# A change to a kernel

A Trainium2 kernel in raw Bass. Each change is traced through the code before it is run; then its result is given, and at the end why.

## The inputs

From the reference program:

~~~python
kernel_name = 'mk_sandwich_d1_jaxref_r4_7a4c79'
_drawn_inputs = setup_inputs
def setup_inputs(seed: int=0):
    np.random.seed(seed)
    _w = jnp.asarray
    def _L0_attn_setup():
        import jax, jax.numpy as jnp
        import numpy as np
        B, N, D = (8, 256, 256)
        H = 16
        HD = D // H
        key = jax.random.key(seed)
        ks = jax.random.split(key, 5)
        s = 0.02
        return {'x': jax.random.normal(ks[0], (B, N, D), dtype=jnp.float32), 'w_attn': jax.random.normal(ks[1], (D, 3 * D), dtype=jnp.float32) * s, 'b_attn': jnp.zeros((3 * D,), dtype=jnp.float32), 'w_proj': jax.random.normal(ks[2], (D, D), dtype=jnp.float32) * s, 'b_proj': jnp.zeros((D,), dtype=jnp.float32)}
    _L0_attn_in = _L0_attn_setup()
    def _L0_ffn_setup():
        import jax, jax.numpy as jnp
        import numpy as np
        D_IN, D_HID = (256, 1024)
        def _ternary(key, shape):
            return jax.random.randint(key, shape, -1, 2).astype(jnp.float32)
        def _tlin(x, w, s):
            return jnp.einsum('bsi,oi->bso', x, w) * s
        key = jax.random.key(seed)
        ks = jax.random.split(key, 12)
        inv = lambda fan: 1.0 / np.sqrt(fan).astype(np.float32)
        return {'x': jax.random.normal(ks[0], (4, 512, D_IN), dtype=jnp.float32), 'w1_w': _ternary(ks[1], (D_HID, D_IN)), 'w1_s': jax.random.uniform(ks[2], (D_HID,), dtype=jnp.float32) * inv(D_IN), 'w2_w': _ternary(ks[3], (D_HID, D_IN)), 'w2_s': jax.random.uniform(ks[4], (D_HID,), dtype=jnp.float32) * inv(D_IN), 'h1_w': _ternary(ks[5], (D_HID, D_HID)), 'h1_s': jax.random.uniform(ks[6], (D_HID,), dtype=jnp.float32) * inv(D_HID), 'h2_w': _ternary(ks[7], (D_HID, D_HID)), 'h2_s': jax.random.uniform(ks[8], (D_HID,), dtype=jnp.float32) * inv(D_HID), 'w3_w': _ternary(ks[9], (D_IN, D_HID)), 'w3_s': jax.random.uniform(ks[10], (D_IN,), dtype=jnp.float32) * inv(D_HID)}
    _L0_ffn_in = _L0_ffn_setup()
    _d = {'L0_attn_x': _L0_attn_in['x'], 'L0_attn_w_attn': _L0_attn_in['w_attn'], 'L0_attn_b_attn': _L0_attn_in['b_attn'], 'L0_attn_w_proj': _L0_attn_in['w_proj'], 'L0_attn_b_proj': _L0_attn_in['b_proj'], 'L0_ffn_w1_w': _L0_ffn_in['w1_w'], 'L0_ffn_w1_s': _L0_ffn_in['w1_s'], 'L0_ffn_w2_w': _L0_ffn_in['w2_w'], 'L0_ffn_w2_s': _L0_ffn_in['w2_s'], 'L0_ffn_h1_w': _L0_ffn_in['h1_w'], 'L0_ffn_h1_s': _L0_ffn_in['h1_s'], 'L0_ffn_h2_w': _L0_ffn_in['h2_w'], 'L0_ffn_h2_s': _L0_ffn_in['h2_s'], 'L0_ffn_w3_w': _L0_ffn_in['w3_w'], 'L0_ffn_w3_s': _L0_ffn_in['w3_s']}
    _x0 = _d['L0_attn_x']
    _d['L0_attn_x'] = jax.random.normal(jax.random.fold_in(jax.random.key(seed), 1), (1, 4096, 256), dtype=_x0.dtype)
    del _x0
    return _d
def setup_inputs(seed=0):
    import zlib
    import numpy as np
    out = dict(_drawn_inputs(seed))
    spreads = {'L0_attn_b_attn': (0.0, 0.1), 'L0_attn_b_proj': (0.0, 0.1)}
    factors = {}
    for name, (base, spread) in spreads.items():
        noise = np.random.default_rng([zlib.crc32(name.encode()), seed]).standard_normal(out[name].shape)
        drawn = base * np.exp(spread * noise) if base else spread * noise
        out[name] = jnp.asarray(drawn.astype(out[name].dtype))
    for name, factor in factors.items():
        out[name] = (out[name] * factor).astype(out[name].dtype)
    return out
~~~

## The kernel

This version passes the check below. Parts that the changes do not touch are left out, as marked.

~~~python
from contextlib import ExitStack
import concourse.bass as bass
from concourse import mybir
F32 = mybir.dt.float32
BF = mybir.dt.bfloat16
FR = mybir.dt.float32r
I32 = mybir.dt.int32
ALU = mybir.AluOpType
ACT = mybir.ActivationFunctionType
AX = mybir.AxisListType
T = 4096
D = 256
H = 16
HD = 16
F = 1024
CW = 512
NC = T // CW
GH = 4
NG = H // GH
SLOTS = 4
PBN = 8
LSTEP = 3
ORDERS = [[0, 1, 2, 3, 4, 5, 6, 7], [6, 0, 7, 1, 5, 2, 4, 3],
          [3, 4, 2, 5, 1, 7, 0, 6], [7, 6, 5, 4, 3, 2, 1, 0]]
LEAD = 6.0
LEAD_END = 9.0
RING = 7
OUB = 7
PAHEAD = 4
MARGIN = 5
FIRST = -18
TURN = 2
TURN_STEPS = 1.0
TURN_LEAD = 3.4
TURN_FIRST = 2.6
NEG = -1.0e30
EPS = 1e-5
KPART = [0, 0, 1]
QPART = [0, 1, 0]
ROWS = 48
UNITS = [(g, c) for g in range(NG) for c in ORDERS[g]]
NU = len(UNITS)
LENGTH = [4 * c + 4 for _, c in UNITS]
BEGIN = [sum(LENGTH[:u]) for u in range(NU + 1)]
STEPS = BEGIN[NU]
PIECES = [2 * GH * (c + 1) for _, c in UNITS]
PBEGIN = [sum(PIECES[:u]) for u in range(NU + 1)]
MASKED = [2 * sum(k >= 4 * c for _, c in UNITS[:u] for k in range(4 * c + 4)) for u in range(NU)]
ORDER = list(range(NC - 1, -1, -1))
AHEAD_CALLS, CHUNK_CALLS = 21, 7
FEATURES = (0, 2, 1, 3)
PLACE = {f: n for n, f in enumerate(FEATURES)}
SPLIT_FROM = 84
SPLIT_AHEAD = 6
BACK_CALL = 66
FLAG_BEHIND = 3
CHUNK_TIME = 10.0
class Lane:
    def __init__(self, e):
        self.e = e
        self.seen = {}
    def wait_ge(self, sem, value):
        if self.seen.get(sem.name, 0) < value:
            self.e.wait_ge(sem, value)
            self.seen[sem.name] = value
def weight(c, qt, k):
    return 1.0 if k < c else 0.15 + 0.85 * (qt + 1) / 4
def chunk_ends():
    return [FIRST * 3 / 2, FIRST, FIRST / 2] + [BEGIN[c - 1] - 7 - PAHEAD for c in range(3, NC)]
def full_steps(t):
    found = min(t, BEGIN[NC])
    for u in range(1, NC):
        found -= min(max(t - (BEGIN[u + 1] - 4), 0), 4)
    return found
# ... lines 75 to 79 left out
    def to_clock(t):
        i = min(max(int(t // 1), 0), len(clock) - 2)
        return clock[i] + (t - i) * (clock[i + 1] - clock[i])
    def to_step(v):
        i = sum(x <= v for x in clock[1:-1])
        return i + (v - clock[i]) / (clock[i + 1] - clock[i])
# ... lines 86 to 91 left out
    def work(u):
        return done[PBEGIN[u] - PBEGIN[NC]]
# ... lines 94 to 148 left out
DUE = row_max_times()
def row_times():
    found = []
    for u in range(NU):
        n = PBEGIN[u + 1]
        at = DUE[n - 1]
        if u == 0:
            at += TURN_FIRST
        elif u >= NC:
            at = max(at, min(at + (TURN_STEPS if u < NU - 3 else 2 * TURN_STEPS),
                             BEGIN[u] - TURN_LEAD))
        else:
            while (n < min(PBEGIN[u + 1] + TURN, PBEGIN[NU])
                   and DUE[n] < BEGIN[u] - TURN_LEAD):
                at = DUE[n]
                n += 1
        found.append(at)
    return found
ROW_TIMES = row_times()
def beats():
    due = DUE
    ends = chunk_ends()
    chunk = called = queued = turned = 0
    at = -40
    turns, loads, unloaded = [], [], []
    def advance(upto):
        nonlocal chunk, called, queued, turned, at
        said = ""
        t = min(at, upto)
        while True:
            while chunk < NC:
# ... lines 180 to 200 left out
            t = min(t + 0.1, upto)
        at = t
        turns.append(said)
    step = 0
# ... lines 205 to 216 left out
def stages():
    for f in FEATURES:
        yield "qk", f
    yield "v", 0
    yield "v", 2
def inputs(turned, projected):
    yield from turned(0)
    for c in range(NC):
        ahead = turned(c + 1) if c + 1 < NC else iter(())
        parts = projected(c)
        for _ in range(CHUNK_CALLS):
            for _ in range(3):
                next(ahead, None)
            next(parts, None)
            yield
def build(nc, x, w_attn, b_attn, b_qk, w_proj, b_proj, w1t, w1_s, w2t, w2_s, h1t, h1_s, h2t, h2_s,
          w3t, w3_s, ident, out):
    scr = nc.dram_tensor("qk_parts", (2, 2 * D, T), F32, kind="Internal").ap()
    mscr = nc.dram_tensor("row_max", (NG * NC, 2, GH * CW), F32, kind="Internal").ap()
    oscr = nc.dram_tensor("attn_out", (D, T), F32, kind="Internal").ap()
    dscr = nc.dram_tensor("attn_den", (NC, H, CW), F32, kind="Internal").ap()
    rscr = nc.dram_tensor("attn_rec", (NC, H, CW), F32, kind="Internal").ap()
    h2hi = nc.dram_tensor("h2_hi", (F, F), F32, kind="Internal").ap()
    lows = {n: nc.dram_tensor(f"low_{n}", shape, F32, kind="Internal").ap()
            for n, shape in (("w1", (D, F)), ("w2", (D, F)), ("h1", (F, F)), ("h2", (F, F)),
                             ("w3", (F, D)))}
    ctx = ExitStack()
    with ctx:
        def sb(name, shape, dt=F32):
            return ctx.enter_context(nc.sbuf_tensor(name, shape, dt))
        def sem(name):
            return ctx.enter_context(nc.semaphore(name))
        base = -(-nc.sbuf_base // 32) * 32
        sb("area", [128, 18432 + 16384 + 8192 + 8704])
        def at(name, first, n, dt=F32):
            return nc.alloc_sbuf_tensor_at(name, [128, n], dt, offset=base + 4 * first)
        A0, A1, A2, A3 = 0, 18432, 18432 + 16384, 18432 + 16384 + 8192
        r4 = at("r4", A0, 18432)
        ks = at("ks", A1, 16384, FR)
        qs = at("qs", A2, 4096, FR)
        pb = at("pb", A2 + 4096, 4096)
        vals = at("V", A3, 8704)
        V = vals[:, :].rearrange("p (t h d) -> p t h d", t=T // 128, h=H)
        wres = at("wres", A0, 14336, FR)
        tail = at("tail", A0 + 14336, 3072)
        wst = at("wst", A0 + 14336 + 3072, 1024, FR)
        h2r = at("h2r", A1, 8192, FR)
        hbr = at("hbr", A1 + 8192, 8192, FR)
        har = at("har", A2, 8192, FR)
        xtr = at("xtr", A3, 4352, FR)
        late3 = at("late3", A3 + 4352, 4352)
        wlr = at("wlr", A0 + 14336 + 3072, 1024, FR)
        acc = sb("acc", [128, 44])
        accs = sb("accs", [128, 1])
        one = sb("one", [128, 1])
        flag = sb("flag", [1, 1])
        idf = sb("idf", [128, 128])
        pick_a = sb("pick_a", [128, 128], BF)
        pick_b = sb("pick_b", [128, 128], BF)
        tri = sb("tri", [128, 64], BF)
        wa = r4[:, 14336:15872].rearrange("p (k n) -> p k n", k=2)
        wa_qk = [at("wa_qk0", A0 + 17408, 512, FR), sb("wa_qk1", [128, 512], FR)]
        wa_v = [at(f"wa_v{k}", A0 + 17920 + 256 * k, 256, FR) for k in range(2)]
        wa_lo = [at(f"wa_lo{k}", A0 + 14336 + 768 * k, 768, FR) for k in range(2)]
        ba = sb("ba", [128, 4])
        bv = r4[:, 15872:16128]
# ... lines 283 to 290 left out
        ps = ctx.enter_context(nc.psum_tensor("ps", [128, 8, 512], F32))
        KS = ks[:, :].rearrange("p (b h t) -> p b h t", b=2, h=2)
        QS = qs[:, :].rearrange("p (s h t) -> p s h t", s=SLOTS, h=2)
        PB = pb[:, :].rearrange("p (n t) -> p n t", n=PBN)
        def cut(b):
            v = r4[:, 7168 * b:7168 * b + 2048]
            return (v[:, 0:1024].rearrange("p (i d) -> p i d", i=4),
                    [at(f"turned{b}{i}", A0 + 7168 * b + first, 1024, FR)[:, :].rearrange(
                        "p (k t) -> p k t", k=2) for i, first in enumerate((1024, 6144))],
                    at(f"parts{b}", A0 + 7168 * b + 2048, 4096, FR)[:, :].rearrange(
                        "p (i f t) -> p i f t", i=2, f=4))
        bufs = [cut(0), cut(1)]
        INX = [b[0] for b in bufs]
        INT = [b[1] for b in bufs]
        TP = [b[2] for b in bufs]
        OB = tail[:, 2048:3072].rearrange("p (b t) -> p b t", b=2)
# ... lines 307 to 311 left out
        WP = tail[:, 0:512].rearrange("p (k n) -> p k n", k=2)
# ... lines 313 to 317 left out
        RD = [tail[:, 800 + 64 * i:864 + 64 * i] for i in range(2)]
        STG = [tail[:, 1024 + 512 * i:1536 + 512 * i] for i in range(2)]
        LO = wst[:, 0:512]
        HI = wst[:, 512:1024]
        XX = [late3[:, 1024 * b:1024 + 1024 * b].rearrange("p (i d) -> p i d", i=4)
              for b in range(2)]
        YY = late3[:, 2048:3072].rearrange("p (i d) -> p i d", i=4)
        OT = late3[:, 3072:4096].rearrange("p (k t) -> p k t", k=2)
        ZZ = late3[:, 3072:4096].rearrange("p (i d) -> p i d", i=4)
        BP = late3[:, 4096:4352]
        DN = tail[:, 2048:3072].rearrange("p (k t) -> p k t", k=2)
        DN0 = late3[:, 1024:2048].rearrange("p (k t) -> p k t", k=2)
        SG = [tail[:, 1024 + 512 * b:1536 + 512 * b] for b in range(2)]
        XT = [[xtr[:, first + 1024 * i:first + 1024 * i + 1024].rearrange(
            "p (k t) -> p k t", k=2) for i in range(2)] for first in (2304, 0)]
        HA = [har[:, 4096 * i:4096 * i + 4096].rearrange("p (k t) -> p k t", k=8) for i in range(2)]
        HB = [hbr[:, 4096 * i:4096 * i + 4096].rearrange("p (k t) -> p k t", k=8) for i in range(2)]
        WL = wlr[:, :]
        s_id = sem("s_id")
        s_w = sem("s_w")
        s_c = sem("s_c")
        s_g = sem("s_g")
        s_ko = sem("s_ko")
        s_x = [sem("s_x0"), sem("s_x1")]
        s_bn = sem("s_bn")
        s_ag = sem("s_ag")
        s_vv = sem("s_vv")
        s_pw = sem("s_pw")
        s_xn = sem("s_xn")
        s_tr = sem("s_tr")
        s_xt = sem("s_xt")
        s_xl = sem("s_xl")
        s_ah = sem("s_ah")
        s_al = sem("s_al")
        s_qk = sem("s_qk")
        s_hi = sem("s_hi")
        s_lo = sem("s_lo")
        s_v = sem("s_v")
        s_ve = sem("s_ve")
        s_scr = [sem("s_scr0"), sem("s_scr1")]
        s_scs = [sem("s_scs0"), sem("s_scs1")]
# ... lines 359 to 411 left out
        NSC = 4 * STEPS
        NS = 44
        H2_TILES = range(24, 40)
        def st_done(u):
            return 4 * BEGIN[u + 1]
        def os_done(u):
            return 128 * (u // 2 + 1)
        def flushes(c):
            return [u for u in range(NU) if UNITS[u][1] == c]
        def split_tiles():
            n = 0
            for name, src, res in (("w1", w1t, W1), ("w2", w2t, W2), ("h1", h1t, H1),
                                   ("h2", h2t, None), ("w3", w3t, W3)):
                K, N = src.shape
                kk, nn = max(1, 512 // N), min(512, N)
                for k in range(0, K // 128, kk):
                    for j in range(0, N, nn):
                        yield n, name, src, res, kk, slice(k, k + kk), slice(j, j + nn)
                        n += 1
        def part(a, ks, js):
            return a.rearrange("(k p) n -> p k n", p=128)[:, ks, js]
        bank_of = {}
        ring_last = []
        def tensor_program(e):
# ... lines 436 to 438 left out
            def take(what, freed):
                nonlocal taken
                r = taken % RING
                taken += 1
                bank_of[what] = ps[:, r, :]
                w.wait_ge(*ring_free[r])
                ring_free[r] = freed
                return bank_of[what]
# ... lines 447 to 459 left out
            def projected(c):
                hi, lo = INT[c % 2]
                for kind, f in stages():
                    if kind == "qk":
                        w.wait_ge(s_xt, 2 * c + 2)
                        w.wait_ge(s_ah, 4)
                        bank = take(("qk", c, f), (s_hi, 4 * c + PLACE[f] + 1))
                        fs = slice(128 * f, 128 * f + 128)
                        for k in range(2):
                            e.matmul(bank, wa_qk[k][:, fs], hi[:, k, :], start=(k == 0),
# ... lines 470 to 478 left out
                    if kind == "v":
                        bank = take(("v", c, f), (s_ve, 4 * c + f + 2))
                        w.wait_ge(s_al, 4)
                        for i in (f, f + 1):
                            sums = bank[:, D * (i % 2):D * (i % 2) + D]
                            ts = slice(128 * i, 128 * i + 128)
                            for k in range(2):
                                low = wa_lo[k][:, 2 * D:3 * D]
                                e.matmul(sums, hi[:, k, ts], wa_v[k][:, :], start=(k == 0),
                                         stop=False)
                                e.matmul(sums, hi[:, k, ts], low, start=False, stop=False)
                                mm_ = e.matmul(sums, lo[:, k, ts], wa_v[k][:, :], start=False,
                                               stop=(k == 1))
                            mm_.then_inc(s_v, 1)
                    yield
            def pieces():
                n = 0
                for u, (g, c) in enumerate(UNITS):
                    for p in range(2):
                        for qt in range(4):
                            for k in range(c + 1):
                                wide = CW if k < c else 128 * (qt + 1)
                                w.wait_ge(s_ql[u % SLOTS], 96 * (u // SLOTS + 1))
                                w.wait_ge(s_kl[g], 96 * (k + 1))
                                banks = [take(("piece", n, j), (s_mx, 2 * n + j + 1))
                                         for j in range(2)]
                                for j in range(2):
                                    rows = slice(64 * j, 64 * j + ROWS)
                                    mm_ = e.matmul(
                                        banks[j][:, 0:wide],
                                        QS[rows, u % SLOTS, p, 128 * qt:128 * qt + 128],
                                        KS[rows, g % 2, p, CW * k:CW * k + wide], start=True,
                                        stop=k < c, tile_position=(64 * j, 0))
                                    if k < c:
                                        mm_.then_inc(s_ap, 1)
                                if k == c:
                                    w.wait_ge(s_c, 11)
                                    w.wait_ge(s_g, 5)
                                    for pick, first in ((pick_a, wide - 128), (pick_b, wide - 64)):
                                        for j in range(2):
                                            rows = slice(64 * j, 64 * j + 64)
                                            mm_ = e.matmul(
                                                banks[j][:, first:first + 64], pick[rows, :],
                                                tri[rows, :], start=False, stop=pick is pick_b,
                                                tile_position=(64 * j, 0))
                                            if pick is pick_b:
                                                mm_.then_inc(s_ap, 1)
                                n += 1
                                yield
            def rows():
                for v in range(NU):
                    bank = take(("rows", v), (s_ms, 3 * v + 3))
                    w.wait_ge(s_ms, 3 * v + 1)
                    e.transpose(bank[0:16, 0:128], mm[:, :], idf[:, :]).then_inc(s_mt, 1)
                    yield
            def front_a(n):
                yield
                yield
                for i in range(4):
                    w.wait_ge(s_on, 2 * n + 2)
                    w.wait_ge(s_wl, 96)
                    bank = take(("proj", n, i), (s_y, 4 * n + i + 1))
                    for k in range(2):
                        mm_ = e.matmul(bank[:, 0:D], OT[:, k, 128 * i:128 * i + 128],
                                       WP[:, k, :], start=(k == 0), stop=(k == 1))
                    mm_.then_inc(s_pj, 1)
                    yield
# ... lines 546 to 562 left out
            def parts(kt, c):
                off = 128 * max(0, kt - 4 * c)
                if kt == 0 or off >= CW // 2:
                    return None, slice(off, CW)
                return slice(off, CW // 2), slice(CW // 2, CW)
            work = {"c": inputs(turned, projected), "p": pieces(), "r": rows()}
            def beat(n):
                for kind in turns[n]:
                    next(work[kind])
# ... lines 572 to 582 left out
                        mm_ = e.transpose(bank[:, 128 * i:128 * i + 128],
                                          YY[:, i, 128 * k:128 * k + 128], idf[:, :])
                    mm_.then_inc(s_t3, 1)
            step = 0
            late = None
            for u, (g, c) in enumerate(UNITS):
                for kt in range(LENGTH[u]):
                    beat(3 * step)
                    off = 128 * max(0, kt - 4 * c)
                    for p in range(2):
                        w.wait_ge(s_ko, 128)
                        w.wait_ge(s_mr[u % SLOTS], 32 * (u // SLOTS + 1))
                        w.wait_ge(s_ql[u % SLOTS], 96 * (u // SLOTS + 1))
                        w.wait_ge(s_kl[g], 96 * (kt // 4 + 1))
                        n = 4 * step + 2 * p
                        banks = [take(("score", n + j), (s_ex, n + j + 1)) for j in range(2)]
                        for j in range(2):
                            rows = slice(64 * j, 64 * j + ROWS + 2)
                            mm_ = e.matmul(banks[j][:, off:CW],
                                           KS[rows, g % 2, p, 128 * kt:128 * kt + 128],
                                           QS[rows, u % SLOTS, p, off:CW], start=True,
                                           stop=True, tile_position=(64 * j, 0))
                            mm_.then_inc(s_sT, 1)
                        beat(3 * step + p + 1)
                        if late is not None:
                            cols = parts(late[2], UNITS[late[1]][1])[p]
                            if cols is not None:
                                values(*late, cols)
                    late = (step, u, kt)
                    step += 1
                    if u == NU - 4 and kt == 0:
                        early = early_front()
                    if u == NU - 4 and kt == FLAG_BEHIND:
                        w.wait_ge(s_fl, 1)
                        bank = take("flag", (s_fl, 3))
# ... lines 618 to 627 left out
        def tensor_late(e, general):
# ... lines 629 to 636 left out
            def take(what):
                nonlocal taken
                r = taken % 8
                taken += 1
                bank_of[what] = ps[:, r, :]
                if free8[r]:
                    w.wait_ge(*free8[r])
                return r, bank_of[what]
            def low(nk, wide):
                nonlocal lows_used
                lows_used += 1
                return WL[:, 0:nk * wide].rearrange("p (k n) -> p k n", k=nk)
            def front_b(n):
                for k in range(2):
                    w.wait_ge(s_yr, 4 * n + 4)
                    r, bank = take(("back", n, k))
                    for i in range(4):
                        mm_ = e.transpose(bank[:, 128 * i:128 * i + 128],
                                          YY[:, i, 128 * k:128 * k + 128], idf[:, :])
                    mm_.then_inc(s_t3, 1)
                    free8[r] = (s_c4, 2 * n + k + 1)
            def front_a(n):
                yield
                yield
                for i in range(4):
                    w.wait_ge(s_on, 2 * n + 2)
                    r, bank = take(("proj", n, i))
                    for k in range(2):
                        mm_ = e.matmul(bank[:, 0:D], OT[:, k, 128 * i:128 * i + 128], WP[:, k, :],
                                       start=(k == 0), stop=(k == 1))
                    mm_.then_inc(s_pj, 1)
                    free8[r] = (s_y, 4 * n + i + 1)
                    yield
            def product(what, W, m, src, nk, ready):
                r, bank = take(what)
                ms = slice(128 * m, 128 * m + 128)
                if general:
                    rest = low(nk, 128)
# ... lines 675 to 688 left out
            for n in range(NC):
# ... lines 690 to 712 left out
                for i in range(4):
                    r, bank = take(("w3", n, i))
                    isl = slice(128 * i, 128 * i + 128)
                    for k in range(8):
                        if general and k % 4 == 0:
# ... lines 718 to 731 left out
        def vector_program(e):
# ... lines 733 to 738 left out
                for i, a in enumerate(tiles):
                    e.bn_stats(stats[:, i, :], a).then_inc(s_bn, 1)
                    yield
                w.wait_ge(s_bn, 4 * n + 4)
                for i in range(4):
                    e.bn_aggr(mv[:, i, :], stats[:, i, :]).then_inc(s_ag, 1)
                yield
                w.wait_ge(s_ag, 4 * n + 4)
                e.tensor_scalar(ve[:, :], mv[:, :, 0:2].rearrange("p i c -> p c i")[:, 1, :], EPS,
                                None, ALU.add).then_inc(s_vv, 1)
                yield
                yield
            e.memset(half[:, :], -0.5).then_inc(s_c, 1)
            e.memset(one[:, :], 1.0).then_inc(s_c, 1)
            e.memset(pick_a[:, :], 0.0).then_inc(s_c, 1)
            e.memset(pick_b[:, :], 0.0).then_inc(s_c, 1)
            e.memset(ps[:, OUB, :], 0.0).then_inc(s_c, 1)
            w.wait_ge(s_id, 16)
            w.wait_ge(s_c, 4)
            for f in (0, 64):
                rows = slice(f, f + 64)
                e.tensor_copy(pick_a[rows, 0:63], idf[rows, f:f + 63]).then_inc(s_c, 1)
                e.tensor_copy(pick_b[rows, 0:64], idf[rows, f + 63:f + 64].to_broadcast(
                    [64, 64])).then_inc(s_c, 1)
                e.tensor_copy(pick_b[rows, 64:127], idf[rows, f:f + 63]).then_inc(s_c, 1)
            def statistics(c):
                w.wait_ge(s_x[c % 2], 16 * (c // 2 + 1))
                yield from norm_steps([INX[c % 2][:, i, :] for i in range(4)])
            def turned(c):
                X = INX[c % 2]
                if c == 0:
                    for _ in statistics(0):
                        pass
                for _ in range(6):
                    yield
# ... lines 774 to 798 left out
            def projected(c):
                b = c % 2
                for kind, f in stages():
                    if kind == "v":
                        for i in (f, f + 1):
                            w.wait_ge(s_v, 4 * c + f + 2)
                            w.wait_ge(s_w, 48)
                            w.wait_ge(s_g, 7)
                            e.tensor_tensor(
                                V[:, 4 * c + i, :, 0:HD],
# ... lines 809 to 811 left out
            def pieces():
                n = 0
                for u, (g, c) in enumerate(UNITS):
                    for p in range(2):
                        for qt in range(4):
                            for k in range(c + 1):
# ... lines 818 to 830 left out
                                yield
            def rows():
                for u in range(NU):
                    bank = bank_of["rows", u]
                    w.wait_ge(s_mt, u + 1)
                    if u:
# ... lines 837 to 844 left out
            def front_a(n):
                b = n % 2
                X = XX[b]
# ... lines 848 to 881 left out
            def reciprocal(n):
                b = n % 2
                w.wait_ge(s_dn[b], 16 * (n // 2 + 1))
                e.reciprocal(RD[b], RD[b]).then_inc(s_rc, 1)
# ... lines 886 to 898 left out
            def front_b(n):
                b = n % 2
                for k in range(2):
                    w.wait_ge(s_c3, 2 * n + k + 1)
                    e.tensor_tensor(XT[b][1][:, k, :], bank_of["back", n, k], XT[b][0][:, k, :],
                                    ALU.subtract).then_inc(s_c4, 1)
            work = {"c": inputs(turned, projected), "p": pieces(), "r": rows()}
            def beat(n):
                for kind in turns[n]:
                    next(work[kind])
# ... lines 909 to 926 left out
            def two_parts(bank, dst, n, j, m):
                w.wait_ge(s_sp, 24 * n + j + 1)
                e.tensor_tensor(dst[1][:, m, :], bank, dst[0][:, m, :],
                                ALU.subtract).then_inc(s_sq, 1)
            def output(n):
                X = XX[n % 2]
                w.wait_ge(s_z, 4 * n + 4)
                yield from norm_steps([ZZ[:, i, :] for i in range(4)])
                for i in range(4):
                    w.wait_ge(s_pw, norms)
                    e.tensor_scalar(ZZ[:, i, :], ZZ[:, i, :], mv[:, i, 0:1], rstd[:, i:i + 1],
                                    ALU.subtract, ALU.mult).then_inc(s_zn, 1)
                    yield
                w.wait_ge(s_zn, 4 * n + 4)
                e.tensor_tensor(X, X, ZZ, ALU.add).then_inc(s_zo, 1)
                yield
            def last_output():
                n, before = NC - 1, norms
                X = XX[n % 2]
# ... lines 946 to 966 left out
            def before_front(n, behind):
                if n < NC:
                    for _ in range(5):
                        next(behind, None)
                        yield
                    reciprocal(n)
                for _ in behind:
                    yield
            def beside_front(n):
                for _ in range(4):
                    yield
                yield from front_a(n)
# ... lines 979 to 1018 left out
        def scalar_program(e):
            w = Lane(e)
            def turned(c):
                for _ in range(12):
                    yield
                for k in range(2):
                    w.wait_ge(s_tr, 2 * c + k + 1)
                    if c >= 2:
                        w.wait_ge(s_v, 4 * (c - 2) + 4)
                    e.copy(INT[c % 2][0][:, k, :], bank_of["turn", c, k]).then_inc(s_xt, 1)
                for _ in range(9):
                    yield
# ... lines 1031 to 1045 left out
            def flush(u, steps):
                w.wait_ge(s_pv, steps)
                if u >= 2:
                    w.wait_ge(s_os[u % 2], os_done(u - 2))
                e.copy(OB[:, u % 2, :], ps[:, OUB, :]).then_inc(s_oc, 1)
# ... lines 1051 to 1071 left out
            def beat(n):
                for kind in turns[n]:
                    if kind == "c":
                        next(chunks)
            def front_b(n):
                b = n % 2
                for k in range(2):
                    w.wait_ge(s_t3, 2 * n + k + 1)
                    if n >= 2:
                        w.wait_ge(s_mm, 32 * (n - 2) + 16)
                    e.copy(XT[b][0][:, k, :], bank_of["back", n, k]).then_inc(s_c3, 1)
            def early_front():
                for _ in range(BACK_CALL + 1):
                    yield
                w.wait_ge(s_pv, BEGIN[NU - 2])
                front_b(0)
# ... lines 1088 to 1093 left out
            for u, (g, c) in enumerate(UNITS):
                for kt in range(LENGTH[u]):
                    off = 128 * max(0, kt - 4 * c)
                    beat(3 * step)
                    for p in range(2):
                        for h in (2 * p, 2 * p + 1):
                            n = 4 * step + h
                            w.wait_ge(s_sT, n + 1)
                            w.wait_ge(s_ko, 128)
                            if step >= 2:
                                w.wait_ge(s_pv, step - 1)
# ... lines 1105 to 1121 left out
            def two_parts(bank, dst, n, j, m):
                e.copy(dst[0][:, m, :], bank).then_inc(s_sp, 1)
# ... lines 1124 to 1154 left out
        def gpsimd_program(e):
            w = Lane(e)
            def root(n):
                w.wait_ge(s_vv, n + 1)
                e.tensor_tensor(rstd[:, :], ve[:, :], half[:, :], ALU.pow).then_inc(s_pw, 1)
            halves = (slice(0, 64), slice(64, 128))
            e.memset(tri[:, :], 0.0).then_inc(s_g, 1)
            w.wait_ge(s_g, 1)
            for rows in halves:
                e.affine_select(out=tri[rows, :], in_=tri[rows, :], compare_op=ALU.is_ge,
                                fill=NEG, base=0, pattern=[[-1, 64]],
                                channel_multiplier=1).then_inc(s_g, 1)
            w.wait_ge(s_g, 3)
            for rows in halves:
                e.affine_select(out=tri[rows, :], in_=tri[rows, :], compare_op=ALU.is_ge,
                                fill=NEG, base=62, pattern=[[0, 64]],
                                channel_multiplier=-1).then_inc(s_g, 1)
            w.wait_ge(s_g, 5)
            e.memset(pb[0:2, :], 1.0).then_inc(s_g, 1)
            w.wait_ge(s_g, 6)
            e.memset(V[:, :, :, HD:HD + 1], 1.0).then_inc(s_g, 1)
            w.wait_ge(s_c, 1)
            w.wait_ge(s_g, 7)
            def turned(c):
                if c == 0:
                    root(0)
                    for k in range(2):
                        w.wait_ge(s_ah, 2 * k + 1)
                        e.tensor_tensor(wa_lo[k][:, 0:2 * D], wa[:, k, 0:2 * D],
                                        wa_qk[k][:, :].bitcast(F32), ALU.subtract).then_inc(s_al, 1)
                    for k in range(2):
                        w.wait_ge(s_ah, 4)
                        e.tensor_tensor(wa_lo[k][:, 2 * D:3 * D], wa[:, k, 2 * D:3 * D],
                                        wa_v[k][:, :].bitcast(F32), ALU.subtract).then_inc(s_al, 1)
                for _ in range(18):
                    yield
# ... lines 1191 to 1221 left out
            def early_front():
                for _ in range(12 + 14 + 2 + 4 + 6):
                    yield
                root(NC)
                for _ in range(1 + 4 + 4 + 6):
                    yield
                root(NC + 1)
            def masks(u, step, kt, p):
                n = MASKED[u] + 2 * (kt - 4 * UNITS[u][1]) + p
                off = 128 * (kt - 4 * UNITS[u][1])
                first = (4 * step + 2 * p) % PBN
                a = PB[:, first:first + 2, off:off + 128]
                w.wait_ge(s_ex, 4 * step + 2 * p + 2)
                if n:
                    w.wait_ge(s_pm, n)
                e.affine_select(out=a, in_=a, compare_op=ALU.is_ge, fill=0.0, base=0,
                                pattern=[[0, 2], [1, 128]], channel_multiplier=-1).then_inc(s_pm, 1)
# ... lines 1239 to 1265 left out
        def sync_program(e):
            w = Lane(e)
            def dma(dst, src):
                dst, src = (a.bitcast(F32) if a.dtype == FR else a for a in (dst, src))
                return e.dma_start(dst, src)
            def load_x(c):
                if c >= 2:
                    w.wait_ge(s_tr, 2 * (c - 1))
                dma(INX[c % 2], x[c * CW:(c + 1) * CW, :].rearrange(
                    "(i p) d -> p i d", p=128)).then_inc(s_x[c % 2], 16)
            load_x(0)
            dma(idf[:, :], ident).then_inc(s_id, 16)
            dma(wa, w_attn.rearrange("(k p) n -> p k n", p=128)).then_inc(s_w, 16)
            dma(ba[:, :], b_qk).then_inc(s_w, 16)
            dma(bv, b_attn[2 * D:3 * D].rearrange("(a n) -> a n", a=1)
                .to_broadcast([128, D])).then_inc(s_w, 16)
            load_x(1)
            w.wait_ge(s_g, 6)
            for b in range(2):
                for j in range(2):
                    for h in range(2):
                        dma(KS[64 * j + ROWS:64 * j + ROWS + 2, b, h, :],
                            pb[0:2, :]).then_inc(s_ko, 16)
            def load_k(g, c):
                w.wait_ge((s_scr if g < 2 else s_scs)[c % 2], 32 * (c // 2 + 1))
                if g >= 2:
                    w.wait_ge(s_sT, st_done(NC * (g - 1) - 1))
                for j in range(2):
                    for i in range(3):
                        first = 64 * j + 16 * i
                        dma(KS[first:first + 16, g % 2, :, c * CW:(c + 1) * CW],
                            scr[KPART[i], D + 64 * g:D + 64 * g + 64, c * CW:(c + 1) * CW]
                            .rearrange("(h j d) t -> j d h t", j=2, d=HD)[j]).then_inc(s_kl[g], 16)
            def load_q(u):
                g, c = UNITS[u]
                w.wait_ge((s_scr if g < 2 else s_scs)[c % 2], 32 * (c // 2 + 1))
                if u >= SLOTS:
                    w.wait_ge(s_sT, st_done(u - SLOTS))
                for j in range(2):
                    for i in range(3):
                        first = 64 * j + 16 * i
                        dma(QS[first:first + 16, u % SLOTS, :, :],
                            scr[QPART[i], 64 * g:64 * g + 64, c * CW:(c + 1) * CW].rearrange(
                                "(h j d) t -> j d h t", j=2, d=HD)[j]).then_inc(
                                    s_ql[u % SLOTS], 16)
            def turned(c):
                for _ in range(13):
                    yield
                if c + 2 < NC:
                    load_x(c + 2)
                for _ in range(8):
                    yield
            def projected(c):
                def store(first, signal):
                    for i in range(2):
                        dma(scr[i].rearrange("(f p) t -> p f t", p=128)[
                            :, first:4:2, c * CW:(c + 1) * CW],
                            TP[c % 2][:, i, first:4:2, :]).then_inc(signal[c % 2], 16)
# ... lines 1324 to 1332 left out
            def loads():
                for c in range(NC):
                    while c not in stored:
                        yield
                    load_k(0, c)
                    yield
                    load_q(c)
                    yield
                    for n in range(c - 2, c + 1 if c == NC - 1 else c - 1):
                        if n >= 0:
                            load_k(1, n)
                            yield
            def rows():
                for v in range(NU):
                    s = v % SLOTS
                    w.wait_ge(s_ms, 3 * v + 3)
                    dma(mscr[v].rearrange("i (p q) -> p i q", q=128),
                        m1[:, :, :]).then_inc(s_mw[v % 2], 16)
                    w.wait_ge(s_mw[v % 2], 16 * (v // 2 + 1))
                    if v >= SLOTS:
                        w.wait_ge(s_sT, st_done(v - SLOTS))
                    for j in range(2):
                        dma(QS[64 * j + ROWS:64 * j + ROWS + 2, s, :, :],
                            mscr[v].rearrange("i (h j t) -> j i h t", j=2, t=CW)[j]
                            ).then_inc(s_mr[s], 16)
                    yield
            def flush(u):
                g, c = UNITS[u]
                w.wait_ge(s_oc, u + 1)
                for h in range(GH):
                    dma(oscr[16 * (GH * g + h):16 * (GH * g + h) + 16, c * CW:(c + 1) * CW],
                        OB[32 * h:32 * h + 16, u % 2, :]).then_inc(s_os[u % 2], 16)
                    dma(dscr[c, GH * g + h:GH * g + h + 1, :],
                        OB[32 * h + 16:32 * h + 17, u % 2, :]).then_inc(s_os[u % 2], 16)
            def split():
                w.wait_ge(s_scr[0], 128)
                w.wait_ge(s_scs[0], 128)
                w.wait_ge(s_scr[1], 128)
                w.wait_ge(s_scs[1], 128)
                w.wait_ge(s_tr, 16)
# ... lines 1373 to 1380 left out
                def load(n):
                    _, _, src, _, kk, ks, js = tiles[n]
                    if n >= 2:
                        w.wait_ge(s_wa, n - 1)
                    dma(STG[n % 2].rearrange("p (k n) -> p k n", k=kk),
                        part(src, ks, js)).then_inc(s_wx[n % 2], 16)
# ... lines 1387 to 1401 left out
            def load_den(n):
                b, c = n % 2, ORDER[n]
                for u in flushes(c):
                    w.wait_ge(s_os[u % 2], os_done(u))
                dma(RD[b], dscr[c].rearrange("h (j t) -> (h j) t", t=64)).then_inc(s_dn[b], 16)
            def store_rec(n):
                b, c = n % 2, ORDER[n]
                w.wait_ge(s_rc, n + 1)
                dma(rscr[c].rearrange("h (j t) -> (h j) t", t=64), RD[b]).then_inc(s_rs[b], 16)
            def load_rec(n, dn):
                b, c = n % 2, ORDER[n]
                w.wait_ge(s_rs[b], 16 * (n // 2 + 1))
                for k in range(2):
                    for h in range(8):
                        dma(dn[16 * h:16 * h + 16, k, :], rscr[c, 8 * k + h:8 * k + h + 1, :]
                            .to_broadcast([16, CW])).then_inc(s_dr[b], 16)
# ... lines 1418 to 1433 left out
            def v_free():
                w.wait_ge(s_sT, st_done(NU - 5))
                w.wait_ge(s_pv, BEGIN[NU - 4])
            def load_h2(k):
                dma(H2[:, k, :], h2hi[128 * k:128 * k + 128, :]).then_inc(s_h2, 16)
# ... lines 1439 to 1457 left out
            stored = []
            work = {"c": inputs(turned, projected), "r": rows()}
            beside, weights = loads(), split()
            def beat(n):
                for kind in turns[n]:
                    if kind in work:
                        next(work[kind])
                    next(beside, None)
# ... lines 1466 to 1498 left out
        def sync_late(e, general):
            w = Lane(e)
            def dma(dst, src):
                dst, src = (a.bitcast(F32) if a.dtype == FR else a for a in (dst, src))
                return e.dma_start(dst, src)
            used = 0
            def low_weights(name, k0, k1, n0, n1):
                nonlocal used
                if general:
                    if used:
                        w.wait_ge(s_wf, used)
                    dma(WL[:, 0:(k1 - k0) * (n1 - n0)].rearrange("p (k n) -> p k n", k=k1 - k0),
                        part(lows[name], slice(k0, k1), slice(n0, n1))).then_inc(s_wr, 16)
                    used += 1
            def before_front(n, behind):
# ... lines 1514 to 1533 left out
            def load_in(n):
                b, c = n % 2, ORDER[n]
                w.wait_ge(s_pj, 4 * n)
                if n >= 2:
                    w.wait_ge(s_zo, n - 1)
                dma(OT, oscr.rearrange("(k p) t -> p k t", p=128)[
                    :, :, c * CW:(c + 1) * CW]).then_inc(s_in[b], 16)
                if n >= 2:
                    w.wait_ge(s_out[b], 16 * (n // 2))
                dma(XX[b], x[c * CW:(c + 1) * CW, :].rearrange(
                    "(i p) d -> p i d", p=128)).then_inc(s_in[b], 16)
# ... lines 1545 to 1584 left out
        def late(e, program):
            e.wait_ge(s_fl, 3)
            value = e.value_load(flag[:, :].bitcast(I32))
            with e.If(value == 0):
                program(e, False)
            with e.Else():
                program(e, True)
        @block.tensor
        def _(e):
            tensor_program(e)
            late(e, tensor_late)
        @block.sync
        def _(e):
            sync_program(e)
            late(e, sync_late)
        @block.vector
        def _(e):
            vector_program(e)
        @block.scalar
        def _(e):
            scalar_program(e)
        @block.gpsimd
        def _(e):
            gpsimd_program(e)
def kernel(**inputs):
# ... lines 1610 to 1613 left out
    def a(name):
        return np.asarray(inputs[name])
    def columns(v):
        return v.reshape(-1, 128).T
# ... lines 1618 to 1631 left out
    args = [nc.dram_tensor(k, v.shape, mb.dt.from_np(v.dtype), kind="ExternalInput").ap()
            for k, v in arrays.items()]
    out = nc.dram_tensor("out_0", (T, D), F32, kind="ExternalOutput").ap()
# ... lines 1635 to 1638 left out
~~~

## The check

Each version is built for the chip and then run in the instruction-level simulator with its race detector on. The run must end, and the outputs must be finite and agree with the reference within bounds. A version can fail by a data race, a semaphore race, a deadlock, NaN or inf, wrong values, a read of memory that it has not written, or a refusal by the build. The simulator fills memory that was never written with NaN and refuses most reads of bytes that still belong to an earlier tile.

## Change 1, to the kernel above

~~~diff
--- before.py
+++ after.py
@@ -38,6 +38,7 @@
 KPART = [0, 0, 1]
 QPART = [0, 1, 0]
 ROWS = 48
+TOP = 62
 UNITS = [(g, c) for g in range(NG) for c in ORDERS[g]]
 NU = len(UNITS)
 LENGTH = [4 * c + 4 for _, c in UNITS]
@@ -254,6 +255,7 @@
         r4 = at("r4", A0, 18432)
         ks = at("ks", A1, 16384, FR)
         qs = at("qs", A2, 4096, FR)
+        qs_plain = at("qs_plain", A2, 4096)
         pb = at("pb", A2 + 4096, 4096)
         vals = at("V", A3, 8704)
         V = vals[:, :].rearrange("p (t h d) -> p t h d", t=T // 128, h=H)
@@ -338,6 +340,7 @@
         s_c = sem("s_c")
         s_g = sem("s_g")
         s_ko = sem("s_ko")
+        s_qz = sem("s_qz")
         s_x = [sem("s_x0"), sem("s_x1")]
         s_bn = sem("s_bn")
         s_ag = sem("s_ag")
@@ -500,10 +503,11 @@
                                 wide = CW if k < c else 128 * (qt + 1)
                                 w.wait_ge(s_ql[u % SLOTS], 96 * (u // SLOTS + 1))
                                 w.wait_ge(s_kl[g], 96 * (k + 1))
+                                w.wait_ge(s_ko, 128)
                                 banks = [take(("piece", n, j), (s_mx, 2 * n + j + 1))
                                          for j in range(2)]
                                 for j in range(2):
-                                    rows = slice(64 * j, 64 * j + ROWS)
+                                    rows = slice(64 * j, 64 * j + TOP)
                                     mm_ = e.matmul(
                                         banks[j][:, 0:wide],
                                         QS[rows, u % SLOTS, p, 128 * qt:128 * qt + 128],
@@ -597,7 +601,7 @@
                         n = 4 * step + 2 * p
                         banks = [take(("score", n + j), (s_ex, n + j + 1)) for j in range(2)]
                         for j in range(2):
-                            rows = slice(64 * j, 64 * j + ROWS + 2)
+                            rows = slice(64 * j, 64 * j + 64)
                             mm_ = e.matmul(banks[j][:, off:CW],
                                            KS[rows, g % 2, p, 128 * kt:128 * kt + 128],
                                            QS[rows, u % SLOTS, p, off:CW], start=True,
@@ -753,6 +757,7 @@
             e.memset(pick_a[:, :], 0.0).then_inc(s_c, 1)
             e.memset(pick_b[:, :], 0.0).then_inc(s_c, 1)
             e.memset(ps[:, OUB, :], 0.0).then_inc(s_c, 1)
+            e.memset(qs_plain[:, :], 0.0).then_inc(s_qz, 1)
             w.wait_ge(s_id, 16)
             w.wait_ge(s_c, 4)
             for f in (0, 64):
@@ -1170,7 +1175,7 @@
                                 fill=NEG, base=62, pattern=[[0, 64]],
                                 channel_multiplier=-1).then_inc(s_g, 1)
             w.wait_ge(s_g, 5)
-            e.memset(pb[0:2, :], 1.0).then_inc(s_g, 1)
+            e.memset(pb[0:64 - ROWS, :], 1.0).then_inc(s_g, 1)
             w.wait_ge(s_g, 6)
             e.memset(V[:, :, :, HD:HD + 1], 1.0).then_inc(s_g, 1)
             w.wait_ge(s_c, 1)
@@ -1284,8 +1289,8 @@
             for b in range(2):
                 for j in range(2):
                     for h in range(2):
-                        dma(KS[64 * j + ROWS:64 * j + ROWS + 2, b, h, :],
-                            pb[0:2, :]).then_inc(s_ko, 16)
+                        dma(KS[64 * j + ROWS:64 * j + 64, b, h, :],
+                            pb[0:64 - ROWS, :]).then_inc(s_ko, 16)
             def load_k(g, c):
                 w.wait_ge((s_scr if g < 2 else s_scs)[c % 2], 32 * (c // 2 + 1))
                 if g >= 2:
@@ -1299,6 +1304,7 @@
             def load_q(u):
                 g, c = UNITS[u]
                 w.wait_ge((s_scr if g < 2 else s_scs)[c % 2], 32 * (c // 2 + 1))
+                w.wait_ge(s_qz, 1)
                 if u >= SLOTS:
                     w.wait_ge(s_sT, st_done(u - SLOTS))
                 for j in range(2):
@@ -1352,7 +1358,7 @@
                     if v >= SLOTS:
                         w.wait_ge(s_sT, st_done(v - SLOTS))
                     for j in range(2):
-                        dma(QS[64 * j + ROWS:64 * j + ROWS + 2, s, :, :],
+                        dma(QS[64 * j + TOP:64 * j + 64, s, :, :],
                             mscr[v].rearrange("i (h j t) -> j i h t", j=2, t=CW)[j]
                             ).then_inc(s_mr[s], 16)
                     yield
~~~

### Trace

1. The hunks, in order.
   - `TOP = 62` is a new constant.
   - `qs_plain` is an F32 name for the 4096 words per partition at A2, the bytes of `qs`.
   - `s_qz` is a new semaphore.
   - `pieces` on the tensor queue gains a wait on `s_ko` and reads rows 64j to 64j+61 of QS and KS instead of 48 rows.
   - The score matmul reads 64 rows per half instead of 50.
   - Vector gains a memset of `qs_plain` to 0.0, incrementing `s_qz`.
   - GpSimd memsets `pb[0:16, :]` to 1.0 instead of `pb[0:2, :]`.
   - The eight KS DMAs fill rows 48 to 63 of each half instead of 48 and 49.
   - `load_q` waits `s_qz` for 1.
   - `rows` on sync writes the row maxima to QS rows 62 and 63 of each half instead of 48 and 49.

2. `qs_plain = at("qs_plain", A2, 4096)` covers words A2 to A2+4095. `pb` begins at A2+4096, so the memset stops exactly before it. The name adds no space, because `at` places it inside `area`; `r4`/`tail` and `wa_qk`, `wa_v` and `wa_lo` lie in A0 or in their own tensor. The other name over these bytes is `har`, a late buffer. The operand is 4-byte SBUF at partition 0, legal for VectorE. Could the change of name hide the write? QS is a view of `qs` at the same offset, so the bytes are the same, and 0.0 is the same pattern under F32 and FR.

3. Memset against the QS loads. `e.memset(qs_plain[:, :], 0.0).then_inc(s_qz, 1)` covers all 128 partitions, including rows that `load_q` fills. Could a load land first and be zeroed, or race? `load_q` has `w.wait_ge(s_qz, 1)` ahead of its six `dma` calls. For u=0 the wait is issued; for u=1 and later, `Lane.seen` already holds 1 and the same sync queue has passed it. The only increment of `s_qz` is the memset's, so no other event can satisfy the wait. Ordered.

4. Row-maximum stores against the memset. The `rows` DMA to `QS[64 * j + TOP:64 * j + 64, s, :, :]` has no wait on `s_qz` of its own. For v=0 it waits `s_ms` for 3, which comes from the maxima of unit 0; those come from pieces, and the piece matmuls wait `s_ql[0]` for 96, which only unit 0's `load_q` supplies. So the chain memset, `s_qz`, load, `s_ql`, piece, maxima, store holds. Slots 1 to 3 get their first stores later on the same queue. No race.

5. Does the tensor engine see the zeros? A piece of unit u waits `s_ql[u % SLOTS]` for `96 * (u // SLOTS + 1)`: 96 for u=0, 192 for u=4, 768 for u=31. Six DMAs of 16 make 96, all issued after the sync queue's wait on `s_qz`, so the memset's completion precedes the matmul. Rows 48 to 61 are touched by neither later writer: `load_q` uses `first = 64 * j + 16 * i`, rows 0 to 47, and the maxima use 62 and 63. The zeros survive every slot reuse.

6. KS rows. `pb[0:64 - ROWS, :]` is [16, 4096]; `KS[64 * j + ROWS:64 * j + 64, b, h, :]` is [16, 4096] too. For j=0 that is partitions 48 to 63, for j=1 112 to 127. Over b, j and h there are eight DMAs, so `s_ko` reaches 128. Their source is guarded by `w.wait_ge(s_g, 6)`: tri memset 1, two selects 3, two more 5, `pb` memset 6. The memset starts at partition 0 and writes SBUF, legal for GpSimd. `load_k` writes rows 0 to 47 only, so the ones stay in each buffer through the groups that use it.

7. Could a piece read the ones before they land? Formerly only scores read past row 47 and waited `s_ko` for 128. The added `w.wait_ge(s_ko, 128)` now stands before both piece matmuls. All eight DMAs are needed for 128, so partial counts cannot pass it; the Trainium skill, on DMA, says the full increment is what means the data landed. Those DMAs precede all pumped work on sync and need only `s_g`, so no cycle forms.

8. Could the larger `pb` fill collide with exponentials written into PB? The scalar loop has `w.wait_ge(s_ko, 128)` in the step loop, after the DMAs have read `pb`. GpSimd's own `masks` wait on `s_ex`. Partitions 2 to 15 fall under the same wait as 0 and 1. Closed.

9. Arithmetic of a piece. Rows 0 to 47 give the three-part product as before; rows 48 to 61 add 0.0 times 1.0, fourteen exact zeros. Rows 62 and 63 are outside the slice, so stale maxima of the slot's previous unit cannot enter. For a reused slot, u=4 over u=0, this exclusion matters and holds: 64j+62 is exclusive.

10. Arithmetic of a score. Rows 64j to 64j+63 give the product, fourteen zeros, and the two maximum rows times 1.0. The maxima are awaited by `w.wait_ge(s_mr[u % SLOTS], 32 * (u // SLOTS + 1))`, two DMAs of 16. The store shape is [2, 2, 512] on both sides, from `j i h t` indexed by j. The result equals the old one.

11. Do the maxima DMAs overlap piece reads of the same slot? Store v writes rows 62 and 63; pieces stop at 61, so they are disjoint. Against scores of unit v-4, `w.wait_ge(s_sT, st_done(v - SLOTS))` orders reuse.

12. Tile geometry. 62 and 64 rows starting at partition 0 or 64 fit 64-row tiles at `tile_position=(64 * j, 0)`; the mask matmul uses exactly 64 rows there. The Trainium skill says the tile row must match the operand's start partition, which it does. The two halves still go to separate banks, since `take` is unchanged, and accumulation flags are unchanged: `start=True`, `stop=k < c`, then masks.

13. Late reuse of A1 and A2 as `h2r`, `hbr` and `har`. The printed `v_free` and the score-completion waits belong to the same matmul instructions as before; wider rows add no instruction. Some late writers are left out, but a wait on a matmul's completion covers all its rows, and those buffers were full-height already.

14. Vector neighbours of the memset. It sits between the PSUM memset and `w.wait_ge(s_id, 16)`, reads nothing, and leaves `s_c` counts at 5 then 11, which `w.wait_ge(s_c, 11)` expects.

15. Nothing found fails. The riskiest new access is the piece matmul's read of rows 48 to 61; the QS side is closed by `w.wait_ge(s_qz, 1)` carried through `s_ql`, the KS side by `w.wait_ge(s_ko, 128)`. The forecast is that the version builds, runs to the end and agrees with the reference.

Verdict before the run: it passes the check (chance of passing: 93 in 100).

### Result

The version read memory that it had not written, or went out of bounds.

~~~text
RuntimeError: Attempt to read data for sbuf tensor qs_51 (id: 9) accessed memory that's potentially conflicting with
  - qs_plain_52 (line 253, 
~~~

## Trying a fix

The message, cut after "line 253", says that a read through `qs` met bytes belonging to `qs_plain`; 51, 52 and id 9 label tensors, and 253 is the `return nc.alloc_sbuf_tensor_at` line inside `at`. The added memset writes A2 to A2+4095 under `qs_plain`. `load_q` then retakes rows 0 to 47 of each half through `qs`. Rows 48 to 61 keep the memset's owner, and the first piece matmul, now reading `64 * j + TOP` rows, reads them as QS. The waits order the events correctly; the separate tensor name set the fault off. The repair can write the zeros as `qs` while keeping a plain dtype. A bitcast view does this, as sync's `dma` already does for its KS and QS destinations. No other added name has this slip.

~~~diff
--- before.py
+++ after.py
@@ -256,5 +256,4 @@
         ks = at("ks", A1, 16384, FR)
         qs = at("qs", A2, 4096, FR)
-        qs_plain = at("qs_plain", A2, 4096)
         pb = at("pb", A2 + 4096, 4096)
         vals = at("V", A3, 8704)
@@ -758,5 +757,5 @@
             e.memset(pick_b[:, :], 0.0).then_inc(s_c, 1)
             e.memset(ps[:, OUB, :], 0.0).then_inc(s_c, 1)
-            e.memset(qs_plain[:, :], 0.0).then_inc(s_qz, 1)
+            e.memset(qs[:, :].bitcast(F32), 0.0).then_inc(s_qz, 1)
             w.wait_ge(s_id, 16)
             w.wait_ge(s_c, 4)
~~~

The memset now writes the same bytes under the tensor that the matmuls read, so no foreign owner remains in rows 48 to 61. The space, the single `s_qz` increment and all waits are unchanged. The sync queue already writes `qs` through F32 bitcasts, but no printed compute instruction does. The main risk is that the build objects to a plain F32 memset feeding an FR matmul; a second fault hidden behind the first read is less likely. Chance of passing: 80 in 100.

The patched version passed the check.

The pass confirms that naming the zero fill as `qs` clears the refusal, and it settles the forecast's worry: the build accepts a plain F32 memset ahead of the FR matmuls. The patch only quiets the check: the bytes, the values, the `s_qz` increment and the order are as before. Nothing of the change is given up, and no other printed place needs mending. The piece matmul reads 62 rows of each half, up to but not including row `64 * j + TOP`, not `64 * j + TOP` rows as the text before the patch put it. The patched version was not run on a chip.

## Why change 1 failed

The check decides the case: the simulator "refuses most reads of bytes that still belong to an earlier tile". For most reads, this matmul's among them, bytes last written under one tensor name may not be read under another that overlaps it, and semaphores do not alter that. Before the change the piece matmul stopped at `ROWS` and the score matmul at `ROWS + 2`, so each row read had been written through QS. Only the checker objects, by the code: both names start at A2 with 4096 four-byte words, and 0.0 has the same bits. The failing version on a chip: not run.

The trace in hindsight. Step 2 went wrong. It asked "Could the change of name hide the write?" and closed with "the bytes are the same". That settles the address but not the ownership that the check also tests. Step 5 then noted that rows 48 to 61 "are touched by neither later writer", which is what leaves them with the wrong owner, yet counted it only as proof that the zeros survive.

The printed code offered the contrast: `wa_qk[k][:, :].bitcast(F32)` and the sync queue's `a.bitcast(F32) if a.dtype == FR else a` change the dtype and keep the tensor, while a second `at` at A2 makes a new one. Step 15 named the right read but closed it by semaphores alone. Step 7, on the count of 128, holds.

To carry over. When a change clears a buffer through a second overlapping allocation, list the bytes that no later write under the read name covers; if any are read under that name, the simulator refuses most such reads however well they are ordered, whereas a `bitcast` of the same tensor passes.
